# A change to a kernel

A Trainium2 kernel in raw Bass. Each change is traced through the code before it is run; then its result is given, and at the end why.

## The inputs

From the reference program:

~~~python
kernel_name = 'mk_decoder_preln_d2_seqx_r4_52ee72'
~~~

The reference program's inputs, by name, type and shape:

~~~text
x: float32 [2, 512, 512]
ctx_2048: float32 [2, 1024, 512]
L0_attn_Wq: float32 [512, 512]
L0_attn_Wk: float32 [512, 512]
L0_attn_Wv: float32 [512, 512]
L0_attn_Wo: float32 [512, 512]
L0_xattn_wq: float32 [512, 512]
L0_xattn_bq: float32 [512]
L0_xattn_wkv: float32 [1024, 512]
L0_xattn_bkv: float32 [1024]
L0_xattn_wp: float32 [512, 512]
L0_xattn_bp: float32 [512]
L0_ffn_wg: float32 [8, 512]
L0_ffn_w1: float32 [8, 512, 704]
L0_ffn_w2: float32 [8, 352, 512]
L1_attn_w_project: float32 [1536, 512]
L1_attn_w_out: float32 [512, 512]
L1_xattn_q_w: float32 [512, 2048]
L1_xattn_q_b: float32 [2048]
L1_xattn_k_w: float32 [512, 2048]
L1_xattn_k_b: float32 [2048]
L1_xattn_v_w: float32 [512, 2048]
L1_xattn_v_b: float32 [2048]
L1_xattn_ki_w: float32 [512, 2048]
L1_xattn_ki_b: float32 [2048]
L1_xattn_vi_w: float32 [512, 2048]
L1_xattn_vi_b: float32 [2048]
L1_xattn_o_w: float32 [2048, 512]
L1_xattn_o_b: float32 [512]
L1_xattn_nq_s: float32 [2048]
L1_xattn_nkt_s: float32 [2048]
L1_xattn_nki_s: float32 [2048]
L1_ffn_sw1: float32 [2, 512, 352]
L1_ffn_sb1: float32 [2, 352]
L1_ffn_sw2: float32 [2, 352, 512]
L1_ffn_sb2: float32 [2, 512]
L1_ffn_rw1: float32 [32, 512, 352]
L1_ffn_rb1: float32 [32, 352]
L1_ffn_rw2: float32 [32, 352, 512]
L1_ffn_rb2: float32 [32, 512]
L1_ffn_router_w: float32 [512, 32]
L1_ffn_router_b: float32 [32]
~~~

## The kernel

This version passes the check below. Parts that the changes do not touch are left out, as marked.

~~~python
from contextlib import ExitStack
import numpy as np
import concourse.bass as bass
from concourse import mybir
P = 128
B, S, D = 2, 512, 512
T = B * S
NT = T // P
KC = D // P
H = 16
DH = D // H
HPC = P // DH
CTX = 1024
NE0, NE1, NSH = 8, 32, 2
TOP0, TOP1 = 2, 6
F = 352
FCH = [(0, 128), (128, 128), (256, 96)]
DX = 128
INNER = H * DX
# ... lines 20 to 24 left out
ROUND = 12582912.0
# ... lines 26 to 31 left out
X_AXIS = mybir.AxisListType.X
class Stage:
    def __init__(self, nc, name):
        self.nc, self.name, self.stack, self.sems = nc, name, ExitStack(), []
    def sbuf(self, name, shape, dt=F32):
        return self.stack.enter_context(self.nc.sbuf_tensor(f"{self.name}_{name}", shape, dt))
    def sem(self, name):
        s = self.nc.alloc_semaphore(f"{self.name}_{name}")
        self.sems.append(s)
        return s
# ... lines 42 to 50 left out
def load_constants(nc, g, x, ident, ones):
    with Stage(nc, "init") as st:
        loaded = st.sem("loaded")
        cast = st.sem("cast")
        with nc.Block() as block:
            @block.sync
            def _(sp):
                sp.dma_start(g.x[:, :, :], x.rearrange("(t p) d -> p t d", p=P)).then_inc(loaded, 16)
                sp.dma_start(g.ident[:, :], ident).then_inc(loaded, 16)
                sp.dma_start(g.ones[:, :], ones).then_inc(loaded, 16)
            @block.vector
            def _(dve):
                dve.wait_ge(loaded, 48)
                nc.vector.tensor_copy(g.ident16[:, :], g.ident[:, :]).then_inc(cast, 1)
                nc.vector.memset(g.ln_eps[:, :], LN_EPS).then_inc(cast, 1)
                nc.vector.memset(g.rms_eps[:, :], RMS_EPS).then_inc(cast, 1)
                dve.wait_ge(cast, 3)
def layer_norm(nc, g, name, turn=True, rows_dram=None, prefetch=None):
    with Stage(nc, name) as st:
        stats = st.sbuf("stats", [P, NT, 6])
        mv = st.sbuf("mv", [P, NT, 2])
        std = st.sbuf("std", [P, NT])
        rstd = st.sbuf("rstd", [P, NT])
        xn = st.sbuf("xn", [P, NT, D]) if turn else g.xt[:, :, :].rearrange("p k (a d) -> p (k a) d", d=D)
        stats_done, mean_done, std_done = st.sem("stats_done"), st.sem("mean_done"), st.sem("std_done")
# ... lines 76 to 88 stand in the diff
                        sp.dma_start(rows_dram[a * P:b * P, :].rearrange("(t p) d -> p t d", p=P),
                                     xn[:, a:b, :]).then_inc(rows_stored, 16)
                    sp.wait_ge(rows_stored, 32)
            @block.vector
            def _(dve):
                for t in range(NT):
# ... lines 95 to 105 left out
            def _(act):
                act.wait_ge(mean_done, NT)
                nc.scalar.activation(std[:, :], mv[:, :, 1], ACT.Sqrt, bias=g.ln_eps[:, 0:1]).then_inc(std_done, 1)
                for t in range(NT if turn else 0):
                    act.wait_ge(turned, t + 1)
                    nc.scalar.activation(g.xt[:, :, t * P:(t + 1) * P],
                                         g.ps[:, t % 4, :].rearrange("p (k c) -> p k c", k=KC),
                                         ACT.Copy).then_inc(copied, 1)
# ... lines 114 to 123 left out
def self_attention(nc, g, name, wqkv, wo, rope, mask):
    with Stage(nc, name) as st:
# ... lines 126 to 144 left out
        with Stage(nc, name + "_out") as ou:
            made, added = ou.sem("made"), ou.sem("added")
# ... lines 147 to 159 left out
                def _(dve):
                    for t in range(NT):
                        dve.wait_ge(made, t + 1)
                        nc.vector.tensor_tensor(g.x[:, t, :], g.x[:, t, :], g.ps[:, t % 4, :],
                                                ALU.add).then_inc(added, 1)
# ... lines 165 to 168 left out
    def __init__(self, st, qk):
        self.qk = qk
        self.parts = [st.sbuf(f"parts{n}", [P, 4, S], F32R) for n in range(2)]
        self.packed = [st.sbuf(f"packed{n}", [self.ROWS, HPC, 2, S], F32R) for n in range(2)]
        self.high_done, self.low_done = st.sem("high_done"), st.sem("low_done")
        self.packed_in = [st.sem(f"packed_in{n}") for n in range(2)]
# ... lines 175 to 189 left out
def project_self(nc, g, st, w, w_loaded, rope, qk, v, wos, wo, wo_loaded, masks, mask, heads):
    made, copied = st.sem("made"), st.sem("copied")
    v_made, v_copied = st.sem("v_made"), st.sem("v_copied")
    units = [(c, b, qk[:, part, :, :], part) for part in range(2) for c in range(KC) for b in range(B)]
    RAW = 3
    if rope:
        cos, sin, swap = st.sbuf("cos", [P, S]), st.sbuf("sin", [P, S]), st.sbuf("swap", [P, P])
        raw, rc, rs = st.sbuf("raw", [P, RAW, S]), st.sbuf("rc", [P, 2, S]), st.sbuf("rs", [P, 2, S])
# ... lines 198 to 265 left out
            def _(pool):
                pool.wait_ge(r_loaded, 48)
                for j in range(len(units)):
                    pool.wait_ge(copied, j + 1)
                    if j >= 2:
                        pool.wait_ge(rotated, j - 1)
                    nc.gpsimd.tensor_tensor(rc[:, j % 2, :], raw[:, j % RAW, :], cos[:, :],
                                            ALU.mult).then_inc(cos_done, 1)
# ... lines 274 to 287 left out
def self_core(nc, g, st, heads, v, ot, masks, spare):
    NI, QB, U = B * KC, S // P, 2 * (S // P)
    N = NI * U
    SKEW, LAG, PR = 3, 2, 6
# ... lines 292 to 309 left out
        def _(sp):
            for i in range(2, NI):
                sp.wait_ge(scores, U * (i - 1))
                heads.pack(sp, i)
# ... lines 314 to 432 left out
        def _(pool):
            for u in range(N):
                i, qb, p, n = place(u)
                s = u % PR
                pool.wait_ge(rinv_done, u + 1)
                nc.gpsimd.tensor_tensor(prob[:, 2 * s:2 * s + 2, 0:n], prob[:, 2 * s:2 * s + 2, 0:n],
                                        rinv[:, s, :, 0:1].to_broadcast([P, 2, n]), ALU.mult).then_inc(prob_done, 1)
def cross_core(nc, g, st, packs, v, ot):
# ... lines 441 to 444 left out
    SHARES = ((0, 0, 0, 4, 4, 4, 4, 0), (3, 2, 2, 2, 3, 2, 2, 0))
# ... lines 446 to 537 left out
        def _(pool):
            for n in range(1, SLOTS):
                packs.put_ones(nc, n)
# ... lines 541 to 575 left out
        self.rows = st.sbuf("rows", [self.PIECES, 2, 2, P], F32R)
# ... lines 577 to 579 left out
        self.row_turned, self.row_high, self.row_low = st.sem("row_turned"), st.sem("row_high"), st.sem("row_low")
# ... lines 581 to 669 left out
    top = st.sbuf("top", [P, NT + 2 * KC])
    scale = st.sbuf("scale", [P, NT + 2 * KC])
# ... lines 672 to 678 left out
    raw, low = st.sbuf("raw", [P, HELD, S]), st.sbuf("low", [P, HELD, S], F32R)
# ... lines 680 to 685 left out
    tops, scaled, inverted, shifted, clipped = (st.sem("tops"), st.sem("scaled"), st.sem("inverted"),
                                                st.sem("shifted"), st.sem("clipped"))
    ints = st.sem("ints")
    turned, turned_done = st.sem("turned"), st.sem("turned_done")
    diag_done, row_made, row_done = st.sem("diag_done"), st.sem("row_made"), st.sem("row_done")
# ... lines 691 to 931 left out
def output_cross0(nc, g, st, ot, wpt, wp_scale, bp):
# ... lines 933 to 935 left out
    top, scale, inv = st.sbuf("top", [P, NT]), st.sbuf("scale", [P, NT]), st.sbuf("inv", [P, NT])
# ... lines 937 to 939 left out
    b_loaded, diag_done, row_made, row_done = st.sem("b_loaded"), st.sem("diag_done"), st.sem("row_made"), st.sem("row_done")
    rows, tops, scaled, inverted = st.sem("rows"), st.sem("tops"), st.sem("scaled"), st.sem("inverted")
    shifted, clipped, ints = st.sem("shifted"), st.sem("clipped"), st.sem("ints")
    turned, turned_done, made, y_done, added = (st.sem("turned"), st.sem("turned_done"), st.sem("made"),
                                                st.sem("y_done"), st.sem("added"))
    biased = st.sem("biased")
    with nc.Block() as block:
        @block.sync
        def _(sp):
            sp.dma_start(bps[:, :], bp.partition_broadcast(P)).then_inc(b_loaded, 16)
        @block.gpsimd
        def _(pool):
            pool.wait_ge(b_loaded, 16)
            for t in range(NT):
                nc.gpsimd.tensor_tensor(g.x[:, t, :], g.x[:, t, :], bps[:, :], ALU.add).then_inc(biased, 1)
# ... lines 955 to 988 left out
        def _(dve):
# ... lines 990 to 1007 left out
            for t in range(NT):
# ... lines 1009 to 1015 left out
                nc.vector.tensor_tensor(g.x[:, t, :], g.x[:, t, :], y[:, t % 2, :], ALU.add).then_inc(added, 1)
        def put(act, t):
            act.wait_ge(turned, t + 1)
            nc.scalar.activation(oqt[:, t, :, :],
                                 g.ps[:, t % 2, 0:256].bitcast(BF16).rearrange("p (k c) -> p k c", k=KC),
                                 ACT.Copy).then_inc(turned_done, 1)
        @block.scalar
        def _(act):
            act.wait_ge(row_made, 1)
            nc.scalar.activation(ws_row[:, :], g.ps[:, 7, :], ACT.Copy).then_inc(row_done, 1)
            for t in range(NT):
                act.wait_ge(clipped, t + 1)
                nc.scalar.activation(o_int[:, t, :], rounded[:, t, :], ACT.Copy, bias=-ROUND).then_inc(ints, 1)
# ... lines 1029 to 1084 stand in the diff
            then(nc.vector.tensor_tensor(logit[:, :, :], logit[:, :, :], over(inv[:, :]), ALU.mult))
            for t in range(NT):
# ... lines 1087 to 1105 stand in the diff
    b1, b2 = st.sbuf("b1", [P, NF]), st.sbuf("b2", [1, D])
    ht = st.sbuf("ht", [P, NF, T])
    w1_loaded, w2_loaded = st.sem("w1_loaded"), st.sem("w2_loaded")
    h_made = st.sem("h_made")
    h_done = st.sem("h_done")
    y_made = st.sem("y_made")
    y_added = st.sem("y_added")
    picks_added = st.sem("picks_added")
    stored = st.sem("stored")
    with nc.Block() as block:
        @block.sync
        def _(sp):
            sp.dma_start(w1[:, :, :], a["L1_ffn_sw1"][e].rearrange("(k p) f -> p k f", p=P)).then_inc(w1_loaded, 16)
            sp.dma_start(b1[:, :], a["sb1_cols"][e]).then_inc(w1_loaded, 16)
# ... lines 1120 to 1130 left out
            def _(pool):
                pool_work(pool, picks_added)
        @block.tensor
        def _(pe):
            pe.wait_ge(w1_loaded, 32)
            for u in range(HU):
                half, f = divmod(u, NF)
                f0, fn = FCH[f]
# ... lines 1139 to 1145 left out
            for t in range(NT):
# ... lines 1147 to 1154 left out
                mm.then_inc(y_made, 1)
        @block.scalar
        def _(act):
            act.wait_ge(w1_loaded, 32)
            for u in range(HU):
                half, f = divmod(u, NF)
                f0, fn = FCH[f]
                act.wait_ge(h_made, u + 1)
                nc.scalar.activation(ht[0:fn, f, half * 512:(half + 1) * 512], g.ps[0:fn, u % 4, :], ACT.Relu,
                                     bias=b1[0:fn, f:f + 1]).then_inc(h_done, 1)
        @block.vector
        def _(dve):
            def add(t):
                dve.wait_ge(y_made, t + 1)
                if add_picks is not None:
# ... lines 1170 to 1175 stand in the diff
            else:
                for t in range(HALF):
                    add_picks(dve, t, picks_added)
                for t in range(HALF):
                    add(t)
                    add_picks(dve, HALF + t, picks_added)
                for t in range(HALF, NT):
                    add(t)
# ... lines 1184 to 1291 stand in the diff
    R = 4
    NR = blocks // R
    w1s = [st.sbuf(f"w1_{n}", [P, KC, W1]) for n in range(R)]
    w2s = [st.sbuf(f"w2_{n}", [P, NF, D]) for n in range(R)]
    b1s = st.sbuf("b1s", [P, R, NF])
# ... lines 1297 to 1299 left out
    ht = st.sbuf("ht", [P, 2, NF, P])
# ... lines 1301 to 1310 left out
    h_made = st.sem("h_made")
    silu_done = st.sem("silu_done")
    h_done = st.sem("h_done")
    y_made = st.sem("y_made")
# ... lines 1315 to 1324 left out
    with nc.Block() as block:
# ... lines 1326 to 1339 left out
        def _(pool):
            def put(i, s):
# ... lines 1342 to 1470 left out
def combine(nc, g, st, top_k, places, best, y_dram, last=None):
    RING = 8
    rows = st.sbuf("rows", [P, RING, D])
    loaded = [st.sem(f"loaded{n}") for n in range(RING)]
    def gather(pool, added):
# ... lines 1476 to 1482 left out
    def add_picks(dve, t, added):
        for k in range(top_k):
            n = t * top_k + k
            dve.wait_ge(loaded[n % RING], 16 * (n // RING + 1))
            if k:
                dve.wait_ge(added, n)
            nc.vector.scalar_tensor_tensor(g.x[:, t, :], rows[:, n % RING, :], best[:, t, k:k + 1], g.x[:, t, :],
                                           ALU.mult, ALU.add).then_inc(added, 1)
# ... lines 1491 to 1493 left out
    added = st.sem("added")
    with nc.Block() as block:
        @block.gpsimd
        def _(pool):
            gather(pool, added)
        @block.vector
# ... lines 1500 to 1593 stand in the diff
    q_dram = nc.dram_tensor("q_raw", (B * H, P, S), F32, kind="Internal").ap()
    v_dram = nc.dram_tensor("v_rows", (B * H, NKT, P, DX), F32, kind="Internal").ap()
    with Stage(nc, name) as st:
        rk = st.sbuf("rk", [P, B * CTX])
        rq = st.sbuf("rq", [P, T])
        k_scale = st.sbuf("k_scale", [P, 2, B * H])
        with Stage(nc, name + "_made") as md:
# ... lines 1601 to 1614 left out
def output_cross1(nc, g, st, ot, wo, bo, o_loaded):
    RING = 2
# ... lines 1617 to 1619 left out
    head_made, made, added, biased = st.sem("head_made"), st.sem("made"), st.sem("added"), st.sem("biased")
    with nc.Block() as block:
        @block.gpsimd
        def _(pool):
            pool.wait_ge(o_loaded, 32)
            for t in range(NT):
                nc.gpsimd.tensor_tensor(g.x[:, t, :], g.x[:, t, :], bo[:, :], ALU.add).then_inc(biased, 1)
# ... lines 1627 to 1641 left out
        def _(act):
            act.wait_ge(o_loaded, 32)
            for h in range(H):
                if h >= RING:
                    act.wait_ge(head_made, h - RING + 1)
                nc.scalar.activation(o_high[:, h % RING, :, :], ot[:, h:B * H:H, :], ACT.Copy).then_inc(o_highs, 1)
                nc.scalar.activation(w_high[:, h % RING, :], wo[:, h, :], ACT.Copy).then_inc(w_highs, 1)
# ... lines 1649 to 1665 left out
def project_kq1(nc, g, st, a, ctx_high, ctx_low, k_dram, q_dram, rk, rq, k_scale):
    UH = 6
    EVEN = NIMG // 2 * 2
    NEXT = 3
    NS = B * CTX + T
# ... lines 1671 to 1675 left out
    cols = st.sbuf("cols", [P, 3, H])
    bias = st.sbuf("bias", [P, 2, 3])
    bias_put = st.sem("bias_put")
    norm_cols = st.sbuf("norm_cols", [P, 3, H])
    raw = st.sbuf("raw", [P, UH, 512])
    sums = g.xt[:, 0:NS // T, :].rearrange("p k n -> p (k n)")
# ... lines 1682 to 1690 left out
    b_loaded, made, done = st.sem("b_loaded"), st.sem("made"), st.sem("done")
    squared, summed, zeroed = st.sem("squared"), st.sem("summed"), st.sem("zeroed")
    stored = [st.sem(f"stored{n}") for n in range(UH)]
    total, rooted, inverted, scaled = st.sem("total"), st.sem("rooted"), st.sem("inverted"), st.sem("scaled")
# ... lines 1695 to 1709 left out
            def load(h):
                sp.wait_ge(w_lows, h)
                load_weights(sp, h)
# ... lines 1713 to 1886 left out
def project_v1(nc, g, st, a, ctx_high, ctx_low, v_dram):
# ... lines 1888 to 1890 left out
    EDGE, REST = divmod(NIMG, P)
    assert REST == 1
    RING = 4
# ... lines 1894 to 1896 left out
    rows = g.xt[:, 0:2, :].rearrange("p k (a n) -> p (k a) n", n=512)
    bias = g.xt[:, 2:4, :].rearrange("p k (a n) -> p k a n", n=512)
    loaded = [st.sem(f"loaded{m}") for m in range(2)]
    w_highs, w_lows = st.sem("w_highs"), st.sem("w_lows")
    made, done, edged = st.sem("made"), st.sem("done"), st.sem("edged")
# ... lines 1902 to 1956 left out
        def _(act):
            for n in range(NG):
                if n >= 2:
                    act.wait_ge(made, UT * (n - 1))
                for m in range(2):
                    act.wait_ge(loaded[m], 32 * (n + 1))
                    nc.scalar.activation(w_high[n % 2][:, m, :, :], w[:, m, :, :], ACT.Copy).then_inc(w_highs, 1)
# ... lines 1964 to 1968 left out
        def _(pool):
            pool.wait_ge(w_lows, 2)
            for n in range(1, NG):
                for m in range(2):
                    split_low(pool, nc.gpsimd, n, m)
# ... lines 1974 to 2021 left out
    turned = [st.sem(f"turned{n}") for n in range(2)]
# ... lines 2023 to 2202 left out
            def _(sp):
                sp.dma_start(out.rearrange("(t p) d -> p t d", p=P), g.x[:, :, :]).then_inc(stored, 16)
                sp.wait_ge(stored, 16)
# ... lines 2206 to 2208 left out
        def sb(name, shape, dt=F32):
            return stack.enter_context(nc.sbuf_tensor(name, shape, dt))
        g.x = sb("residual", [P, NT, D])
        g.xt = sb("normed", [P, KC, T])
        g.ident, g.ident16, g.ones = sb("identity", [P, P]), sb("identity16", [P, P], BF16), sb("all_ones", [P, P])
        g.ln_eps, g.rms_eps = sb("ln_eps", [P, 1]), sb("rms_eps", [P, 1])
        g.ps = stack.enter_context(nc.psum_tensor("ps", [P, 8, 512], F32))
# ... lines 2216 to 2260 left out
    sb1 = np.asarray(inputs["L1_ffn_sb1"])
# ... lines 2262 to 2290 left out
~~~

## The check

Each version is built for the chip and then run in the instruction-level simulator with its race detector on. The run must end, and the outputs must be finite and agree with the reference within bounds. A version can fail by a data race, a semaphore race, a deadlock, NaN or inf, wrong values, a read of memory that it has not written, or a refusal by the build. The simulator fills memory that was never written with NaN and refuses most reads of bytes that still belong to an earlier tile. The race detector takes semaphore waits and drains, with what follows from them, as order. Queue order serves between TensorE's matmuls and transposes, except in the row-tile case below; on another engine it does not order a compute instruction's write after an earlier compute instruction's read, whatever the distance. It also counts as data races, when nothing orders them, two engines on one PSUM bank and 32-partition quadrant, reads included; two matmuls from different row tiles of one tiling mode into one bank and quadrant; and two Pool instructions in which different Q7 cores both read or both write the same 16 partitions, the cores being counted from each operand's start partition. A wait on an engine's compute instruction covers its earlier compute instructions. Most reads of SBUF or PSUM bytes last written under another tensor's name are refused, padding included.

## Change 1, to the kernel above

~~~diff
--- before.py
+++ after.py
@@ -76,13 +76,14 @@
         rstd_done, normed, turned, copied = st.sem("rstd_done"), st.sem("normed"), st.sem("turned"), st.sem("copied")
         rows_stored = st.sem("rows_stored")
         with nc.Block() as block:
-            if prefetch is not None:
+            if prefetch is not None and rows_dram is None:
                 @block.sync
                 def _(sp):
                     prefetch(sp)
             if rows_dram is not None:
                 @block.sync
                 def _(sp):
+                    prefetch(sp)
                     for half in range(2):
                         a, b = half * NT // 2, (half + 1) * NT // 2
                         sp.wait_ge(normed, b)
@@ -1029,56 +1030,191 @@
                 if t >= 1:
                     put(act, t - 1)
             put(act, NT - 1)
-def router(nc, g, st, wr, bias, experts, top_k, gates, iota_e, pick, best):
-    w = st.sbuf("w", [P, KC, experts])
-    bs = st.sbuf("bs", [P, experts])
-    logit = st.sbuf("logit", [P, NT, experts])
-    top = st.sbuf("top", [P, NT])
+class RouteLoads:
+    def __init__(self, st, a, experts, wr, bias, shared, b2_rows):
+        self.a, self.wr, self.bias, self.shared, self.b2_rows, self.experts = a, wr, bias, shared, b2_rows, experts
+        self.w = st.sbuf("w", [P, KC, experts])
+        self.bs = st.sbuf("bs", [P, experts]) if bias is not None else None
+        self.iota, self.ids = st.sbuf("iota", [P, P]), st.sbuf("ids", [P, NT])
+        self.earlier = st.sbuf("earlier", [P, P])
+        self.loaded, self.tables_loaded = st.sem("route_loaded"), st.sem("tables_loaded")
+        if shared:
+            self.w1, self.w2 = st.sbuf("sw1", [P, KC, F]), st.sbuf("sw2", [P, len(FCH), D])
+            self.b1, self.b2 = st.sbuf("sb1", [P, len(FCH)]), st.sbuf("b2", [experts + 1, D])
+            self.w1_loaded, self.w2_loaded = st.sem("w1_loaded"), st.sem("w2_loaded")
+    def load(self, sp):
+        a = self.a
+        sp.dma_start(self.w[:, :, :], self.wr.rearrange("(k p) e -> p k e", p=P)).then_inc(self.loaded, 16)
+        if self.bias is not None:
+            sp.dma_start(self.bs[:, :], self.bias.partition_broadcast(P)).then_inc(self.loaded, 16)
+        sp.dma_start(self.iota[:, :], a["iota"].partition_broadcast(P)).then_inc(self.tables_loaded, 16)
+        sp.dma_start(self.ids[:, :], a["ids"]).then_inc(self.tables_loaded, 16)
+        sp.dma_start(self.earlier[:, :], a["earlier"]).then_inc(self.tables_loaded, 16)
+    def load_shared(self, sp, e):
+        a = self.a
+        sp.dma_start(self.w1[:, :, :], a["L1_ffn_sw1"][e].rearrange("(k p) f -> p k f", p=P)).then_inc(self.w1_loaded, 16)
+        sp.dma_start(self.b1[:, :], a["sb1_cols"][e]).then_inc(self.w1_loaded, 16)
+        sp.dma_start(self.b2[0:self.experts, :], self.b2_rows).then_inc(self.w2_loaded, 16)
+        sp.dma_start(self.b2[self.experts:self.experts + 1, :], a["L1_ffn_sb2"][e:e + 1, :]).then_inc(self.w2_loaded, 16)
+        sp.dma_start(self.w2[:, 0:2, :], a["L1_ffn_sw2"][e, 0:256, :].rearrange("(c p) n -> p c n", p=P)
+                     ).then_inc(self.w2_loaded, 16)
+        sp.dma_start(self.w2[0:FCH[2][1], 2, :], a["L1_ffn_sw2"][e, 256:F, :]).then_inc(self.w2_loaded, 16)
+def route(nc, g, st, r, experts, top_k, best, places, block_row, index, blocks):
+    E, NF, HALF = experts, len(FCH), NT // 2
+    shape = [P, NT, E]
+    logit, top = st.sbuf("logit", shape), st.sbuf("top", [P, NT])
     total, inv = st.sbuf("total", [P, NT]), st.sbuf("inv", [P, NT])
     at, atf = st.sbuf("at", [P, NT, 8], U32), st.sbuf("atf", [P, NT, 8])
     ksum, kinv = st.sbuf("ksum", [P, NT]), st.sbuf("kinv", [P, NT])
-    part = st.sbuf("part", [P, NT, experts])
-    iota = st.sbuf("iota", [P, experts])
-    loaded, made, exped, step = st.sem("loaded"), st.sem("made"), st.sem("exped"), st.sem("step")
-    shape = [P, NT, experts]
-    def over(a):
-        return a.rearrange("p (t o) -> p t o", o=1).to_broadcast(shape)
-    with nc.Block() as block:
-        @block.sync
-        def _(sp):
-            sp.dma_start(w[:, :, :], wr.rearrange("(k p) e -> p k e", p=P)).then_inc(loaded, 16)
-            sp.dma_start(iota[:, :], iota_e[0:experts].partition_broadcast(P)).then_inc(loaded, 16)
-            if bias is not None:
-                sp.dma_start(bs[:, :], bias.partition_broadcast(P)).then_inc(loaded, 16)
-        @block.tensor
+    pick, mine = st.sbuf("pick", [P, top_k, NT, E]), st.sbuf("mine", shape, BF16)
+    earlier16, ones16 = st.sbuf("earlier16", [P, P], BF16), st.sbuf("ones16", [P, P], BF16)
+    limits, above = st.sbuf("limits", [P, NT]), st.sbuf("above", [P, E, NT])
+    counts, need = st.sbuf("counts", [P, E]), st.sbuf("need", [P, E])
+    ends = [st.sbuf(f"ends{n}", [P, E]) for n in range(2)]
+    begin, base = st.sbuf("begin", [P, E]), st.sbuf("base", shape)
+    spread = st.sbuf("spread", [P, top_k, NT * E])
+    place, scaled = st.sbuf("place", [P, top_k * NT]), st.sbuf("scaled", [P, top_k * NT])
+    block, at_row = st.sbuf("block", [P, top_k * NT]), st.sbuf("at_row", [P, top_k * NT])
+    spots, owner = st.sbuf("spots", [P, 2, NT, P], F32R), st.sbuf("owner", [P, 2, NT, blocks])
+    tokens = st.sbuf("tokens", [P, 2, NT, blocks], F32R)
+    past, row = st.sbuf("past", [blocks, E]), st.sbuf("row", [blocks, 1])
+    made, exped, step = st.sem("made"), st.sem("exped"), st.sem("step")
+    tables, picked, counted, ranked = st.sem("tables"), st.sem("picked"), st.sem("counted"), st.sem("ranked")
+    spots_done, tokens_done, indexed = st.sem("spots_done"), st.sem("tokens_done"), st.sem("indexed")
+    row_done, row_turned, put = st.sem("row_done"), st.sem("row_turned"), st.sem("put")
+    if r.shared:
+        gates, part = st.sbuf("gates", shape), st.sbuf("part", shape)
+        gt, ht = st.sbuf("gt", [E + 1, T]), st.sbuf("ht", [P, NF, T])
+        share = st.sbuf("share", [P, 1])
+        gated, ones_put, gates_turned, gt_done = st.sem("gated"), st.sem("ones_put"), st.sem("gates_turned"), st.sem("gt_done")
+        h_made, h_done, y_made, y_added = st.sem("h_made"), st.sem("h_done"), st.sem("y_made"), st.sem("y_added")
+    def over(x):
+        return x.rearrange("p (t o) -> p t o", o=1).to_broadcast(shape)
+    def along(x, n):
+        return x.rearrange("p (t o) -> p t o", o=1).to_broadcast([P, NT, n])
+    def across(x, n):
+        return x.rearrange("p (o n) -> p o n", o=1).to_broadcast([P, NT, n])
+    with nc.Block() as blk:
+        if r.shared:
+            @blk.sync
+            def _(sp):
+                r.load_shared(sp, 0)
+        @blk.tensor
         def _(pe):
-            pe.wait_ge(loaded, 32 if bias is None else 48)
+            def hidden(u):
+                half, f = divmod(u, NF)
+                f0, fn = FCH[f]
+                if u >= 4:
+                    pe.wait_ge(h_done, u - 3)
+                for k in range(KC):
+                    mm = nc.tensor.matmul(g.ps[0:fn, 4 + u % 4, :], r.w1[:, k, f0:f0 + fn],
+                                          g.xt[:, k, half * 512:(half + 1) * 512], start=(k == 0), stop=(k == KC - 1))
+                mm.then_inc(h_made, 1)
+            def outputs(t):
+                if t >= 4:
+                    pe.wait_ge(y_added, t - 3)
+                nc.tensor.matmul(g.ps[:, 4 + t % 4, :], gt[:, t * P:(t + 1) * P], r.b2[:, :], start=True, stop=False)
+                for f, (f0, fn) in enumerate(FCH):
+                    mm = nc.tensor.matmul(g.ps[:, 4 + t % 4, :], ht[0:fn, f, t * P:(t + 1) * P], r.w2[0:fn, f, :],
+                                          start=False, stop=(f == NF - 1))
+                mm.then_inc(y_made, 1)
+            pe.wait_ge(r.loaded, 16 if r.bias is None else 32)
             for t in range(NT):
                 for k in range(KC):
-                    mm = nc.tensor.matmul(g.ps[:, 0, t * experts:(t + 1) * experts], g.xt[:, k, t * P:(t + 1) * P],
-                                          w[:, k, :], start=(k == 0), stop=(k == KC - 1))
+                    mm = nc.tensor.matmul(g.ps[:, 0, t * E:(t + 1) * E], g.xt[:, k, t * P:(t + 1) * P], r.w[:, k, :],
+                                          start=(k == 0), stop=(k == KC - 1))
             mm.then_inc(made, 1)
-        @block.scalar
+            if r.shared:
+                pe.wait_ge(r.w1_loaded, 32)
+                for u in range(2 * NF):
+                    hidden(u)
+            pe.wait_ge(tables, 2)
+            pe.wait_ge(counted, 1)
+            for t in range(NT):
+                for j in range(t + 1):
+                    nc.tensor.matmul(g.ps[:, 1, t * E:(t + 1) * E], earlier16[:, :] if j == t else ones16[:, :],
+                                     mine[:, j, :], start=(j == 0), stop=(j == t))
+            for j in range(NT):
+                mm = nc.tensor.matmul(g.ps[:, 2, 0:E], ones16[:, :], mine[:, j, :], start=(j == 0), stop=(j == NT - 1))
+            mm.then_inc(ranked, 1)
+            if r.shared:
+                pe.wait_ge(gated, 1)
+                for t in range(NT):
+                    mm = nc.tensor.transpose(g.ps[0:E, 3 * (t // HALF), t % HALF * P:(t % HALF + 1) * P], gates[:, t, :],
+                                             g.ident[:, :])
+                mm.then_inc(gates_turned, 1)
+                pe.wait_ge(r.w2_loaded, 64)
+                pe.wait_ge(h_done, 2 * NF)
+                pe.wait_ge(ones_put, 1)
+                pe.wait_ge(gt_done, 2)
+                for t in range(HALF):
+                    outputs(t)
+            for k in range(top_k):
+                pe.wait_ge(spots_done, k + 1)
+                pe.wait_ge(tokens_done, k + 1)
+                for t in range(NT):
+                    mm = nc.tensor.matmul(g.ps[:, 0, 0:blocks], spots[:, k % 2, t, :], tokens[:, k % 2, t, :],
+                                          start=(k == 0 and t == 0), stop=(k == top_k - 1 and t == NT - 1))
+                mm.then_inc(indexed, 1)
+            pe.wait_ge(row_done, 1)
+            nc.tensor.transpose(g.ps[0:1, 2, 0:blocks], row[:, :], g.ident[0:blocks, 0:blocks]).then_inc(row_turned, 1)
+            if r.shared:
+                for t in range(HALF, NT):
+                    outputs(t)
+        @blk.scalar
         def _(act):
             act.wait_ge(step, 3)
             nc.scalar.activation(logit[:, :, :], logit[:, :, :], ACT.Exp).then_inc(exped, 1)
-        @block.vector
+            if r.shared:
+                act.wait_ge(r.w1_loaded, 32)
+                for u in range(2 * NF):
+                    half, f = divmod(u, NF)
+                    f0, fn = FCH[f]
+                    act.wait_ge(h_made, u + 1)
+                    nc.scalar.activation(ht[0:fn, f, half * 512:(half + 1) * 512], g.ps[0:fn, 4 + u % 4, :], ACT.Relu,
+                                         bias=r.b1[0:fn, f:f + 1]).then_inc(h_done, 1)
+                act.wait_ge(gates_turned, 1)
+                for half in range(2):
+                    nc.scalar.activation(gt[0:E, half * 512:(half + 1) * 512], g.ps[0:E, 3 * half, :], ACT.Copy,
+                                         scale=float(NSH)).then_inc(gt_done, 1)
+        if r.shared:
+            @blk.gpsimd
+            def _(pool):
+                nc.gpsimd.memset(gt[E:E + 1, :], 1.0).then_inc(ones_put, 1)
+                pool.wait_ge(ones_put, 1)
+                pool.wait_ge(picked, 1)
+                for k in range(top_k):
+                    if k:
+                        pool.wait_ge(gated, 2 * k - 1)
+                    ins = nc.gpsimd.tensor_tensor(gates[:, :, :] if k == 0 else part[:, :, :], pick[:, k],
+                                                  best[:, :, k:k + 1].to_broadcast(shape), ALU.mult)
+                    ins.then_inc(gated, 1)
+                    if k:
+                        pool.wait_ge(gated, 2 * k)
+                        nc.gpsimd.tensor_tensor(gates[:, :, :], gates[:, :, :], part[:, :, :], ALU.add).then_inc(gated, 1)
+        @blk.vector
         def _(dve):
             done = [0]
             def then(ins):
                 ins.then_inc(step, 1)
                 done[0] += 1
                 dve.wait_ge(step, done[0])
-            raw = g.ps[:, 0, 0:NT * experts].rearrange("p (t e) -> p t e", t=NT)
             dve.wait_ge(made, 1)
-            if bias is None:
+            raw = g.ps[:, 0, 0:NT * E].rearrange("p (t e) -> p t e", t=NT)
+            if r.bias is None:
                 then(nc.vector.tensor_copy(logit[:, :, :], raw))
             else:
-                dve.wait_ge(loaded, 48)
+                dve.wait_ge(r.loaded, 32)
                 then(nc.vector.tensor_tensor(logit[:, :, :], raw,
-                                             bs[:, :].rearrange("p (o e) -> p o e", o=1).to_broadcast(shape), ALU.add))
+                                             r.bs[:, :].rearrange("p (o e) -> p o e", o=1).to_broadcast(shape), ALU.add))
             then(nc.vector.tensor_reduce(top[:, :], logit[:, :, :], X_AXIS, ALU.max))
             then(nc.vector.tensor_tensor(logit[:, :, :], logit[:, :, :], over(top[:, :]), ALU.subtract))
+            dve.wait_ge(r.tables_loaded, 48)
+            nc.vector.tensor_copy(earlier16[:, :], r.earlier[:, :]).then_inc(tables, 1)
+            nc.vector.memset(ones16[:, :], 1.0).then_inc(tables, 1)
+            if r.shared:
+                nc.vector.memset(share[:, :], 1.0 / NSH).then_inc(tables, 1)
+            then(nc.vector.tensor_scalar(limits[:, :], r.iota[:, 0:NT], float(P), None, ALU.mult))
             dve.wait_ge(exped, 1)
             then(nc.vector.tensor_reduce(total[:, :], logit[:, :, :], X_AXIS, ALU.add))
             then(nc.vector.reciprocal(inv[:, :], total[:, :]))
@@ -1087,19 +1223,73 @@
                 then(nc.vector.max(best[:, t, :], logit[:, t, :]))
                 then(nc.vector.max_index(at[:, t, :], best[:, t, :], logit[:, t, :]))
             then(nc.vector.tensor_copy(atf[:, :, :], at[:, :, :]))
+            for k in range(top_k):
+                then(nc.vector.tensor_tensor(pick[:, k],
+                                             r.iota[:, 0:E].rearrange("p (o e) -> p o e", o=1).to_broadcast(shape),
+                                             atf[:, :, k:k + 1].to_broadcast(shape), ALU.is_equal))
+            with nc.allow_low_precision(reason="sums of zeros and a single one are exact"):
+                nc.vector.tensor_reduce(mine[:, :, :], pick[:, :, :, :].rearrange("p k t e -> p t e k"), X_AXIS,
+                                        ALU.add).then_inc(counted, 1)
             then(nc.vector.tensor_reduce(ksum[:, :], best[:, :, 0:top_k], X_AXIS, ALU.add))
             then(nc.vector.tensor_scalar(ksum[:, :], ksum[:, :], TOPK_EPS, None, ALU.add))
             then(nc.vector.reciprocal(kinv[:, :], ksum[:, :]))
             then(nc.vector.tensor_tensor(best[:, :, :], best[:, :, :],
                                          kinv[:, :].rearrange("p (t o) -> p t o", o=1).to_broadcast([P, NT, 8]), ALU.mult))
+            nc.vector.tensor_copy(kinv[:, :], ksum[:, :]).then_inc(picked, 1)
+            dve.wait_ge(ranked, 1)
+            then(nc.vector.tensor_copy(counts[:, :], g.ps[:, 2, 0:E]))
+            then(nc.vector.tensor_tensor(above[:, :, :],
+                                         counts[:, :].rearrange("p (e o) -> p e o", o=1).to_broadcast([P, E, NT]),
+                                         limits[:, :].rearrange("p (o n) -> p o n", o=1).to_broadcast([P, E, NT]),
+                                         ALU.is_gt))
+            then(nc.vector.tensor_reduce(need[:, :], above[:, :, :], X_AXIS, ALU.add))
+            then(nc.vector.tensor_copy(ends[0][:, :], need[:, :]))
+            w, n = 1, 0
+            while w < E:
+                then(nc.vector.tensor_copy(ends[1 - n][:, 0:w], ends[n][:, 0:w]))
+                then(nc.vector.tensor_tensor(ends[1 - n][:, w:E], ends[n][:, w:E], ends[n][:, 0:E - w], ALU.add))
+                w, n = 2 * w, 1 - n
+            end = ends[n]
+            then(nc.vector.tensor_tensor(begin[:, :], end[:, :], need[:, :], ALU.subtract))
+            then(nc.vector.tensor_scalar(begin[:, :], begin[:, :], float(P), None, ALU.mult))
+            then(nc.vector.tensor_tensor(base[:, :, :], g.ps[:, 1, 0:NT * E].rearrange("p (t e) -> p t e", t=NT),
+                                         begin[:, :].rearrange("p (o e) -> p o e", o=1).to_broadcast(shape), ALU.add))
+            then(nc.vector.tensor_tensor(spread[:, :, :], pick[:, :, :, :].rearrange("p k t e -> p k (t e)"),
+                                         base[:, :, :].rearrange("p (o t) e -> p o (t e)", o=1).to_broadcast(
+                                             [P, top_k, NT * E]), ALU.mult))
+            then(nc.vector.tensor_reduce(place[:, :], spread[:, :, :].rearrange("p k (t e) -> p (k t) e", t=NT), X_AXIS,
+                                         ALU.add))
+            then(nc.vector.tensor_scalar(scaled[:, :], place[:, :], 1.0 / P, -0.5 * (P - 1) / P, ALU.mult, ALU.add))
+            then(nc.vector.tensor_scalar(scaled[:, :], scaled[:, :], ROUND, None, ALU.add))
+            then(nc.vector.tensor_scalar(block[:, :], scaled[:, :], -ROUND, None, ALU.add))
+            then(nc.vector.scalar_tensor_tensor(at_row[:, :], block[:, :], -float(P), place[:, :], ALU.mult, ALU.add))
             for k in range(top_k):
-                then(nc.vector.tensor_tensor(pick[:, k], iota[:, :].rearrange("p (o e) -> p o e", o=1).to_broadcast(shape),
-                                             atf[:, :, k:k + 1].to_broadcast(shape), ALU.is_equal))
-                then(nc.vector.tensor_tensor(gates if k == 0 else part[:, :, :], pick[:, k],
-                                             best[:, :, k:k + 1].to_broadcast(shape), ALU.mult))
-                if k:
-                    then(nc.vector.tensor_tensor(gates, gates, part[:, :, :], ALU.add))
-def shared_expert(nc, g, st, a, e, share, pool_work=None, top_k=0, add_picks=None, out=None):
+                if k >= 2:
+                    dve.wait_ge(indexed, k - 1)
+                cols = slice(k * NT, (k + 1) * NT)
+                then(nc.vector.tensor_tensor(owner[:, k % 2, :, :], across(r.iota[:, 0:blocks], blocks),
+                                             along(block[:, cols], blocks), ALU.is_equal))
+                nc.vector.tensor_tensor(tokens[:, k % 2, :, :], owner[:, k % 2, :, :], along(r.ids[:, :], blocks),
+                                        ALU.mult).then_inc(tokens_done, 1)
+                nc.vector.tensor_tensor(spots[:, k % 2, :, :], across(r.iota[:, :], P), along(at_row[:, cols], P),
+                                        ALU.is_equal).then_inc(spots_done, 1)
+            then(nc.vector.tensor_tensor(past[:, :], r.ids[0:blocks, 0:1].to_broadcast([blocks, E]), end[0:blocks, :],
+                                         ALU.is_ge))
+            then(nc.vector.tensor_reduce(row[:, :], past[:, :], X_AXIS, ALU.add))
+            nc.vector.tensor_scalar(row[:, :], row[:, :], float(E - 1), None, ALU.min).then_inc(row_done, 1)
+            nc.vector.tensor_copy(places[:, :], place[:, :]).then_inc(put, 1)
+            dve.wait_ge(indexed, top_k)
+            nc.vector.tensor_copy(index[:, :], g.ps[:, 0, 0:blocks]).then_inc(put, 1)
+            dve.wait_ge(row_turned, 1)
+            nc.vector.tensor_copy(block_row[:, :], g.ps[0:1, 2, 0:blocks]).then_inc(put, 1)
+            if r.shared:
+                dve.wait_ge(tables, 3)
+                for t in range(NT):
+                    dve.wait_ge(y_made, t + 1)
+                    nc.vector.scalar_tensor_tensor(g.x[:, t, :], g.ps[:, 4 + t % 4, :], share[:, 0:1], g.x[:, t, :],
+                                                   ALU.mult, ALU.add).then_inc(y_added, 1)
+            dve.wait_ge(put, 3)
+def shared_expert(nc, g, st, a, e, share, share_set, pool_work=None, top_k=0, add_picks=None, out=None):
     NF, HALF = len(FCH), NT // 2
     HU = 2 * NF
     w1, w2 = st.sbuf("w1", [P, KC, F]), st.sbuf("w2", [P, NF, D])
@@ -1170,6 +1360,8 @@
                     dve.wait_ge(picks_added, top_k * (t + 1))
                 nc.vector.scalar_tensor_tensor(g.x[:, t, :], g.ps[:, 4 + t % 4, :], share[:, 0:1], g.x[:, t, :],
                                                ALU.mult, ALU.add).then_inc(y_added, 1)
+            nc.vector.memset(share[:, :], 1.0 / NSH).then_inc(share_set, 1)
+            dve.wait_ge(share_set, 1)
             if add_picks is None:
                 for t in range(NT):
                     add(t)
@@ -1184,108 +1376,6 @@
 def blocks_bound(experts, top_k):
     most = (T * top_k + experts * (P - 1)) // P
     return -(-most // 4) * 4
-def place_tokens(nc, g, st, a, experts, top_k, pick, places, block_row, blocks, zeros_stored, table):
-    mine = st.sbuf("mine", [P, NT, experts])
-    earlier = st.sbuf("earlier", [P, P])
-    iota = st.sbuf("iota", [P, P])
-    limits = st.sbuf("limits", [P, NT])
-    above = st.sbuf("above", [P, experts, NT])
-    counts = st.sbuf("counts", [P, experts])
-    need = st.sbuf("need", [P, experts])
-    ends = [st.sbuf(f"ends{n}", [P, experts]) for n in range(2)]
-    begin = st.sbuf("begin", [P, experts])
-    base = st.sbuf("base", [P, NT, experts])
-    spread = st.sbuf("spread", [P, top_k, NT * experts])
-    place = st.sbuf("place", [P, top_k * NT])
-    past = st.sbuf("past", [1, blocks, experts])
-    row = st.sbuf("row", [1, blocks])
-    zeros = st.sbuf("zeros", [P, blocks])
-    loaded, step, ranked, zeroed = st.sem("loaded"), st.sem("step"), st.sem("ranked"), st.sem("zeroed")
-    with nc.Block() as block:
-        @block.sync
-        def _(sp):
-            sp.dma_start(earlier[:, :], a["earlier"]).then_inc(loaded, 16)
-            sp.dma_start(iota[:, :], a["iota"].partition_broadcast(P)).then_inc(loaded, 16)
-            sp.wait_ge(zeroed, 1)
-            sp.dma_start(table.rearrange("(p n) o -> p (n o)", p=P), zeros[:, :]).then_inc(zeros_stored, 16)
-        @block.gpsimd
-        def _(pool):
-            nc.gpsimd.memset(zeros[:, :], 0.0).then_inc(zeroed, 1)
-        @block.tensor
-        def _(pe):
-            pe.wait_ge(loaded, 32)
-            pe.wait_ge(step, 1)
-            for t in range(NT):
-                for j in range(t + 1):
-                    nc.tensor.matmul(g.ps[:, 1, t * experts:(t + 1) * experts],
-                                     earlier[:, :] if j == t else g.ones[:, :], mine[:, j, :], start=(j == 0),
-                                     stop=(j == t))
-            for j in range(NT):
-                mm = nc.tensor.matmul(g.ps[:, 2, 0:experts], g.ones[:, :], mine[:, j, :], start=(j == 0),
-                                      stop=(j == NT - 1))
-            mm.then_inc(ranked, 1)
-        @block.vector
-        def _(dve):
-            done = [0]
-            def then(ins):
-                ins.then_inc(step, 1)
-                done[0] += 1
-                dve.wait_ge(step, done[0])
-            then(nc.vector.tensor_reduce(mine[:, :, :], pick.rearrange("p k t e -> p t e k"), X_AXIS, ALU.add))
-            dve.wait_ge(loaded, 32)
-            then(nc.vector.tensor_scalar(limits[:, :], iota[:, 0:NT], float(P), None, ALU.mult))
-            dve.wait_ge(ranked, 1)
-            then(nc.vector.tensor_copy(counts[:, :], g.ps[:, 2, 0:experts]))
-            then(nc.vector.tensor_tensor(above[:, :, :],
-                                         counts[:, :].rearrange("p (e o) -> p e o", o=1).to_broadcast([P, experts, NT]),
-                                         limits[:, :].rearrange("p (o n) -> p o n", o=1).to_broadcast([P, experts, NT]),
-                                         ALU.is_gt))
-            then(nc.vector.tensor_reduce(need[:, :], above[:, :, :], X_AXIS, ALU.add))
-            then(nc.vector.tensor_copy(ends[0][:, :], need[:, :]))
-            w, n = 1, 0
-            while w < experts:
-                then(nc.vector.tensor_copy(ends[1 - n][:, 0:w], ends[n][:, 0:w]))
-                then(nc.vector.tensor_tensor(ends[1 - n][:, w:experts], ends[n][:, w:experts], ends[n][:, 0:experts - w],
-                                             ALU.add))
-                w, n = 2 * w, 1 - n
-            end = ends[n]
-            then(nc.vector.tensor_tensor(begin[:, :], end[:, :], need[:, :], ALU.subtract))
-            then(nc.vector.tensor_scalar(begin[:, :], begin[:, :], float(P), None, ALU.mult))
-            then(nc.vector.tensor_tensor(base[:, :, :],
-                                         g.ps[:, 1, 0:NT * experts].rearrange("p (t e) -> p t e", t=NT),
-                                         begin[:, :].rearrange("p (o e) -> p o e", o=1).to_broadcast([P, NT, experts]),
-                                         ALU.add))
-            then(nc.vector.tensor_tensor(spread[:, :, :], pick.rearrange("p k t e -> p k (t e)"),
-                                         base[:, :, :].rearrange("p (o t) e -> p o (t e)", o=1).to_broadcast(
-                                             [P, top_k, NT * experts]), ALU.mult))
-            then(nc.vector.tensor_reduce(place[:, :], spread[:, :, :].rearrange("p k (t e) -> p (k t) e", t=NT), X_AXIS,
-                                         ALU.add))
-            then(nc.vector.tensor_copy(places[:, :], place[:, :]))
-            then(nc.vector.tensor_tensor(past[:, :, :],
-                                         iota[0:1, 0:blocks].rearrange("p (b o) -> p b o", o=1).to_broadcast(
-                                             [1, blocks, experts]),
-                                         end[0:1, :].rearrange("p (o e) -> p o e", o=1).to_broadcast(
-                                             [1, blocks, experts]), ALU.is_ge))
-            then(nc.vector.tensor_reduce(row[:, :], past[:, :, :], X_AXIS, ALU.add))
-            then(nc.vector.tensor_scalar(row[:, :], row[:, :], float(experts - 1), None, ALU.min))
-            then(nc.vector.tensor_copy(block_row[:, :], row[:, :]))
-def place_tokens_back(nc, g, st, table, blocks, scattered, top_k, index):
-    rows = st.sbuf("rows", [blocks, P])
-    loaded, turned, done = st.sem("loaded"), st.sem("turned"), st.sem("done")
-    with nc.Block() as block:
-        @block.sync
-        def _(sp):
-            sp.wait_ge(scattered, 16 * top_k * NT)
-            sp.dma_start(rows[:, :], table.rearrange("(n p) o -> n (p o)", p=P)).then_inc(loaded, 16)
-        @block.tensor
-        def _(pe):
-            pe.wait_ge(loaded, 16)
-            nc.tensor.transpose(g.ps[:, 0, 0:blocks], rows[:, :], g.ident[0:blocks, 0:blocks]).then_inc(turned, 1)
-        @block.vector
-        def _(dve):
-            dve.wait_ge(turned, 1)
-            nc.vector.tensor_copy(index[:, :], g.ps[:, 0, 0:blocks]).then_inc(done, 1)
-            dve.wait_ge(done, 1)
 def experts_by_block(nc, g, st, w1, w2, b1_cols, gated, blocks, block_row, index, rows_dram, y_dram):
     NF = len(FCH)
     W1 = 2 * F if gated else F
@@ -1500,94 +1590,28 @@
         def _(dve):
             for t in range(NT):
                 add_picks(dve, t, added)
-def scatter_tokens(nc, pool, top_k, ids, places, table, zeros_stored, scattered):
-    pool.wait_ge(zeros_stored, 16)
-    for n in range(top_k * NT):
-        nc.gpsimd.indirect_dma_start(table[:, :], bass.IndirectOffsetOnAxis(ap=places[:, n:n + 1], axis=0),
-                                     ids[:, n % NT:n % NT + 1], None).then_inc(scattered, 16)
 def moe(nc, g, name, a, experts, top_k, wr, br, w1, w2, b1_cols, b2_rows, gated, shared=False, out=None):
     blocks = blocks_bound(experts, top_k)
-    table = nc.dram_tensor(name + "_table", (blocks * P, 1), F32, kind="Internal").ap()
     y_dram = nc.dram_tensor(name + "_y", (blocks * P, D), F32, kind="Internal").ap()
     rows_dram = nc.dram_tensor(name + "_rows", (T, D), F32, kind="Internal").ap()
-    layer_norm(nc, g, name + "_ln", rows_dram=rows_dram)
     with Stage(nc, name) as st:
-        gates = st.sbuf("gates", [P, NT, experts])
         best = st.sbuf("best", [P, NT, 8])
         places = st.sbuf("places", [P, top_k * NT], U32)
         block_row = st.sbuf("block_row", [1, blocks], U32)
         index = st.sbuf("index", [P, blocks], U32)
-        ids = st.sbuf("ids", [P, NT])
         share = st.sbuf("share", [P, 1])
-        zeros_stored, scattered, ids_loaded = st.sem("zeros_stored"), st.sem("scattered"), st.sem("ids_loaded")
-        with Stage(nc, name + "_pick") as pi:
-            pick = pi.sbuf("pick", [P, top_k, NT, experts])
+        with Stage(nc, name + "_loads") as lo:
+            r = RouteLoads(lo, a, experts, wr, br, shared, b2_rows)
+            layer_norm(nc, g, name + "_ln", rows_dram=rows_dram, prefetch=r.load)
             with Stage(nc, name + "_route") as ro:
-                router(nc, g, ro, wr, br, experts, top_k, gates[:, :, :], a["iota"], pick, best)
-            with Stage(nc, name + "_place") as pl:
-                place_tokens(nc, g, pl, a, experts, top_k, pick[:, :, :, :], places, block_row, blocks, zeros_stored, table)
-        with Stage(nc, name + "_ids") as il:
-            set_ = il.sem("set")
-            with nc.Block() as block:
-                @block.sync
-                def _(sp):
-                    sp.dma_start(ids[:, :], a["ids"]).then_inc(ids_loaded, 16)
-                    sp.wait_ge(ids_loaded, 16)
-                @block.vector
-                def _(dve):
-                    nc.vector.memset(share[:, :], 1.0 / NSH).then_inc(set_, 1)
-                    dve.wait_ge(set_, 1)
-        def scatter(pool, _=None):
-            scatter_tokens(nc, pool, top_k, ids, places, table, zeros_stored, scattered)
-        if shared:
-            with Stage(nc, name + "_shared0") as sh:
-                shared_expert(nc, g, sh, a, 0, share, pool_work=scatter)
-            with Stage(nc, name + "_bias") as bi:
-                second_biases(nc, g, bi, experts, gates, b2_rows)
-        else:
-            with nc.Block() as block:
-                @block.gpsimd
-                def _(pool):
-                    scatter(pool)
-        with Stage(nc, name + "_back") as bk:
-            place_tokens_back(nc, g, bk, table, blocks, scattered, top_k, index)
+                route(nc, g, ro, r, experts, top_k, best, places, block_row, index, blocks)
         with Stage(nc, name + "_blocks") as bl:
             experts_by_block(nc, g, bl, w1, w2, b1_cols, gated, blocks, block_row, index, rows_dram, y_dram)
         with Stage(nc, name + "_sum") as su:
+            share_set = su.sem("share_set")
             def beside_shared(gather, add_picks):
-                shared_expert(nc, g, su, a, 1, share, gather, top_k, add_picks, out)
+                shared_expert(nc, g, su, a, 1, share, share_set, gather, top_k, add_picks, out)
             combine(nc, g, su, top_k, places, best, y_dram, beside_shared if shared else None)
-def second_biases(nc, g, st, experts, gates, b2_rows):
-    b2 = st.sbuf("b2", [experts, D])
-    gt = st.sbuf("gt", [experts, T])
-    loaded, turned, done, made, added = (st.sem("loaded"), st.sem("turned"), st.sem("done"), st.sem("made"),
-                                         st.sem("added"))
-    with nc.Block() as block:
-        @block.sync
-        def _(sp):
-            sp.dma_start(b2[:, :], b2_rows).then_inc(loaded, 16)
-        @block.tensor
-        def _(pe):
-            for t in range(NT):
-                mm = nc.tensor.transpose(g.ps[0:experts, t // 4, t % 4 * P:(t % 4 + 1) * P], gates[:, t, :], g.ident[:, :])
-            mm.then_inc(turned, 1)
-            pe.wait_ge(loaded, 16)
-            pe.wait_ge(done, 1)
-            for t in range(NT):
-                if t >= 4:
-                    pe.wait_ge(added, t - 3)
-                nc.tensor.matmul(g.ps[:, 4 + t % 4, :], gt[:, t * P:(t + 1) * P], b2[:, :], start=True,
-                                 stop=True).then_inc(made, 1)
-        @block.scalar
-        def _(act):
-            act.wait_ge(turned, 1)
-            nc.scalar.activation(gt[:, :], g.ps[0:experts, 0:2, :].rearrange("p a n -> p (a n)"),
-                                 ACT.Copy).then_inc(done, 1)
-        @block.vector
-        def _(dve):
-            for t in range(NT):
-                dve.wait_ge(made, t + 1)
-                nc.vector.tensor_tensor(g.x[:, t, :], g.x[:, t, :], g.ps[:, 4 + t % 4, :], ALU.add).then_inc(added, 1)
 def cross_attention1(nc, g, name, a):
     NKT = CTX // P
     k_dram = nc.dram_tensor("k_raw", (B * H, P, CTX), F32, kind="Internal").ap()
~~~

### Trace

1. Hunks, in order.
 - `layer_norm`: with `rows_dram` set, the sync body now calls `prefetch(sp)` first. The lone prefetch block is limited to `rows_dram is None`.
 - `RouteLoads`: `w`, `bs`, `iota`, `ids`, `earlier`, and for the shared layer `sw1`, `sw2`, `sb1`, `b2`; semaphores `route_loaded`, `tables_loaded`, `w1_loaded`, `w2_loaded`.
 - `route`: replaces router, placing, scatter, read-back, shared expert 0 and second biases. PSUM bank 0 holds logits, gate transposes and the index; bank 1 ranks; bank 2 counts and the block row; bank 3 gate transposes; banks 4-7 the expert.
 - `shared_expert`: `share` is set inside, with `share_set`.
 - `place_tokens`, `place_tokens_back`, `scatter_tokens` and `second_biases` are removed, with the DRAM table.
 - `moe`: new nesting of the stages.

2. Shapes. `blocks_bound(8, 2)`: (2048+1016)//128 = 23, rounded up to 24. `blocks_bound(32, 6)`: (6144+4064)//128 = 79, rounded up to 80. Both fit the 128 columns of `iota` and the 128 partitions of `past` and `row`. Logits need 8·32 = 256 columns of bank 0; four gate transposes fill 512. All stay within one bank.

3. Space, shared layer, bytes per partition: `x` and `xt` 32768; loads about 15.5 KiB; in `route`, `pick` 6144, `spread` 6144, `spots` 8192, `owner` and `tokens` 5120 each, `ht` 12288, `gt` 4096, the rest under 10 KiB. The total is near 105 KiB against about 208 KiB. It fits.

4. Load counts. `r.loaded` reaches 16 without bias and 32 with it; PE waits `16 if r.bias is None else 32`, and the vector engine 32 on the bias arm. `tables_loaded` is 3·16 = 48, waited in full. `w1_loaded` gets 2·16 = 32, waited by PE and ACT. `w2_loaded` gets `b2` twice and `w2` twice, 64, matching `pe.wait_ge(r.w2_loaded, 64)`. Full counts mean that all data has landed.

5. Could `tables` reach 2 without `earlier16`? Its increments come from the vector engine alone: `earlier16`, `ones16`, then `share`. PE also waits `counted` 1, issued later on the vector engine, and a wait on an engine's compute instruction covers its earlier compute instructions. Closed.

6. Is `mine` legal and exact? It is BF16, holds 0 or 1, and its reduce stands under `allow_low_precision`. Both operands of the rank matmuls are BF16. Ranks accumulate in fp32. `spots` and `tokens` are both F32R, and token numbers below 1024 are short integers. Unused slots get a sum of zeros, which replaces the removed zeroed table.

7. Rings `k % 2`. For k = 0 and 1 the slots are fresh. At k = 2 the vector engine waits `indexed` 1, so PE has finished slot 0. At k = 5 it waits `indexed` 4, which is the matmuls of k = 3. PE waits both `spots_done` and `tokens_done` at k+1. The `owner` value is read only on the vector engine, with `then` before `tokens`; its rewrite follows `indexed`, which follows the tokens that PE waited for. Ordered.

8. Banks 4-7. `hidden(4)` waits `h_done` 1 and `hidden(5)` waits 2. The first `outputs` waits `h_done` 6. `outputs(4)` waits `y_added` 1, `outputs(7)` waits 4. The final vector loop waits `y_made` t+1 and adds. Bank 4 is thus read before its second write. Does this deadlock? The first four outputs need no add, and the vector engine reaches its adds after `indexed` 6 and `row_turned`, both issued before `outputs(4)`. No cycle.

9. Banks 0, 2 and 3. The raw logits are read by the first `then`, long before `picked`. The gate transposes go to banks 0 and 3; ACT reads both after `gates_turned`; PE waits `gt_done` 2 before index matmuls overwrite bank 0. The counts in bank 2 are read before `row_done`, which the row transpose waits for. No bank conflict.

10. `gt` and its constant row. The memset writes partition 32 on, `gt[E:E + 1]`, ACT writes 0 to 31, and `ones_put` 1 and `gt_done` 2 guard the K = 33 matmul. `b2` has 33 rows, all loaded. The factor 2 on the gates and `share` = 0.5 cancel, so the formula itself is right.

11. The gates, made on Pool. For k = 0 `gates` = pick·best, `gated` becomes 1. For k = 1: wait 1, write `part`, `gated` 2; wait 2, then `nc.gpsimd.tensor_tensor(gates[:, :, :], gates[:, :, :], part[:, :, :], ALU.add)`, `gated` 3. For k = 5, the last: wait 9, `part` makes 10, wait 10, the add makes 11. The complete gates therefore exist at `gated` 11.

12. What does the reader wait for? `pe.wait_ge(gated, 1)`, followed by eight `nc.tensor.transpose(... gates[:, t, :] ...)`. The value 1 covers only the k = 0 product. Does another wait order PE behind the Pool adds? Before the transposes PE waits on `made`, `w1_loaded`, `h_done`, `tables`, `counted` and `ranked`'s own inputs; none comes from Pool. `ones_put` is waited after the transposes, and is an earlier Pool instruction anyway. Does Pool wait for PE? It waits only `ones_put`, `picked` and `gated`. So the five adds into `gates` and PE's reads of it are unordered in both directions.

13. Could a delay hide it? PE may arrive late because of the hidden matmuls, but timing is no order: the detector counts waits and drains. `gated` 1 leaves the writes at 3, 5, 7, 9 and 11 open. In the non-shared layer this path is absent, so the race first arises in the shared layer. With an early read the bias share would also be incomplete, giving wrong values.

14. Remaining places. `best` is final before `picked`, since the `kinv` copy follows a waited step. `share` in `shared_expert` is written and waited before `add`. `prefetch` writes buffers allocated outside the layer norm's stage, under the same names as read. `put` counts three. None adds a fault.

15. Weighing. The build appears legal and no cycle was found. The unordered access to `gates` (Pool add against TensorE transpose) has no closing line on any schedule and comes before any output comparison. The forecast is a data race.

Verdict before the run: it fails with a data race (chance of passing: 3 in 100).

### Result

The version failed with a data race.

~~~text
RaceCondition: Single-core race (core 0)
READ(moe1_route_gates) without proper synchronization with prior op WRITE(moe1_route_gates) which is Pool instruction #659, but this READ is only synchronized with Pool instructions through #649.
Prior Instruction I-17789 :  PL TensorTensor wait:S[moe1_route_gated]>=10 out=[dt.float32@moe1_route_gates_set:[[256, 128], [1, 256]]] in=[dt.float32@moe1_route_gates_set:[[256, 128], [1, 256]], dt.float32@moe1_route_part_set:[[256, 128], [1, 256]]] op=AluOpType.add  update:S[moe1_route_gated]++1
Current Instruction I-17634 :  PE Matmult wait:S[moe1_route_gated]>=1 out=[dt.float32@ps_set:[[4096, 32], [1, 128]]] in=[dt.float32@identity_set:[[128, 128], [1, 128]], dt.float32@moe1_route_gates_set:[[256, 128], [1, 32]]] start_tensor_calc=True stop_tensor_calc=True is_transpose=True tile_size=(128, 32) tile_position=(0, 0) 
~~~

## Trying a fix

Step 12 found this fault: PE's Matmult I-17634, the `gates` transpose, waits `gated` >= 1, synchronized with Pool through #649 only, while I-17789, Pool #659, is the in-place add that waits 10. The transpose must wait for the last increment, `2 * top_k - 1` = 11.

~~~diff
--- before.py
+++ after.py
@@ -1139,5 +1139,5 @@
             mm.then_inc(ranked, 1)
             if r.shared:
-                pe.wait_ge(gated, 1)
+                pe.wait_ge(gated, 2 * top_k - 1)
                 for t in range(NT):
                     mm = nc.tensor.transpose(g.ps[0:E, 3 * (t // HALF), t % HALF * P:(t % HALF + 1) * P], gates[:, t, :],
~~~

The count 11 is the increment of Pool's last add, so all writes of `gates` precede the eight transposes. Pool needs only `picked`, which the vector engine gives before it waits `ranked`, so the longer wait closes no cycle. Buffers and bank use are unchanged. The remaining risk is a second fault in the banks, the 33-row matmul or later stages that this race hid; recounting the waits there shows none. Chance of passing: 88 in 100.

The patched version passed the check.

The run confirms that waiting for `gated` 11 orders the eight transposes behind Pool's last add; the patched version was not run on a chip. The patch cures the fault and gives up no part of the change: it only keeps the transposes from starting before Pool's last add is done. The forecast's "Pool needs only `picked`" holds for other engines; Pool also waits for its own `ones_put` and `gated`.

## Why change 1 failed

The rule comes from the check: a wait on an engine's compute instruction covers that instruction, which raised the semaphore to that value, and the compute instructions before it on that engine. It says nothing of later increments.

Before the change the vector engine made the gates, each step waited through `then`, in the router's block, and `second_biases` transposed them in a later block.

A chip would be harmed too: the Trainium skill's architecture overview says engines run in parallel and unsynced access to the same memory is a real hazard. TensorE could transpose gates missing some picks, giving a wrong bias share (not run).

The trace in hindsight. The forecast of a data race was right. Steps 11 and 12 decided it: one counted `gated` to its last value, and the other set the reader's wait beside it. One detail of step 12 is false: PE does not wait on `made`, which it raises itself; its first wait is on `r.loaded`. The conclusion of the step stands, since neither comes from Pool. The result bears out step 13: a late arrival of TensorE did not hide the race. The patched version differs from the failing one in this wait alone, and its pass supports the closings on bank reuse, the `k % 2` rings and the load counts as far as the check sees them.

To carry over. When a producer that raised a semaphore once becomes a loop that accumulates in place, count the increments to the last write and compare that number with each reader's wait. A wait that matches the first write leaves the rest unordered, unless another wait or a drain, with what follows from them, orders them.
